# A change to a kernel

A Trainium2 kernel in raw Bass. Each change is traced through the code before it is run; then its result is given, and at the end why.

## The inputs

The reference program's inputs, by name, type and shape:

~~~text
x: float32 [16, 128, 128]
ctx_1024: float32 [16, 77, 128]
fside_BxSxS2_0: float32 [16, 128, 77]
mask_BxSxS2_ik1: int32 [16, 128, 77]
mask_BxS2_bf0: bool [16, 77]
mask_BxS2_bk0: bool [16, 77]
g_xattn: float32 [4]
g_ffn: float32 [4]
L0_xattn_wq_k: float32 [128, 128]
L0_xattn_wq_b: float32 [128]
L0_xattn_wk_k: float32 [128, 128]
L0_xattn_wk_b: float32 [128]
L0_xattn_wv_k: float32 [128, 128]
L0_xattn_wv_b: float32 [128]
L0_xattn_wo_k: float32 [128, 128]
L0_xattn_wo_b: float32 [128]
L0_ffn_gate_w: float32 [8, 128]
L0_ffn_w1: float32 [8, 128, 128]
L0_ffn_w2: float32 [8, 128, 128]
L1_xattn_Wq: float32 [128, 128]
L1_xattn_bq: float32 [128]
L1_xattn_Wk: float32 [128, 128]
L1_xattn_bk: float32 [128]
L1_xattn_Wv: float32 [128, 128]
L1_xattn_bv: float32 [128]
L1_xattn_Wo: float32 [128, 128]
L1_xattn_bo: float32 [128]
L1_ffn_router_w: float32 [8, 128]
L1_ffn_router_b: float32 [8]
L1_ffn_w1: float32 [8, 128, 512]
L1_ffn_b1: float32 [8, 512]
L1_ffn_w2: float32 [8, 512, 128]
L1_ffn_b2: float32 [8, 128]
L1_ffn_gamma: float32 [128]
L1_ffn_beta: float32 [128]
L2_xattn_Wq: float32 [128, 1024]
L2_xattn_bq: float32 [1024]
L2_xattn_Wk: float32 [128, 1024]
L2_xattn_bk: float32 [1024]
L2_xattn_Wv: float32 [128, 1024]
L2_xattn_bv: float32 [1024]
L2_xattn_Wo: float32 [1024, 128]
L2_xattn_bo: float32 [128]
L2_ffn_w1: float32 [512, 128]
L2_ffn_b1: float32 [512]
L2_ffn_w2: float32 [128, 512]
L2_ffn_b2: float32 [128]
L3_xattn_ln_g: float32 [128]
L3_xattn_ln_b: float32 [128]
L3_xattn_Wq: float32 [128, 512]
L3_xattn_Wkv: float32 [128, 1024]
L3_xattn_Wo: float32 [512, 128]
L3_ffn_Wr: float32 [128, 8]
L3_ffn_W1: float32 [8, 128, 512]
L3_ffn_b1: float32 [8, 512]
L3_ffn_W2: float32 [8, 512, 128]
L3_ffn_b2: float32 [8, 128]
~~~

## The kernel

This version passes the check below. Parts that the changes do not touch are left out, as marked.

~~~python
from contextlib import ExitStack
import concourse.bass as bass
from concourse import mybir
F32 = mybir.dt.float32
BF16 = mybir.dt.bfloat16
F16 = mybir.dt.float16
FP8 = mybir.dt.float8e4
U8 = mybir.dt.uint8
I32 = mybir.dt.int32
ALU = mybir.AluOpType
ACT = mybir.ActivationFunctionType
AXX = mybir.AxisListType.X
NB, S, D, K2 = 16, 128, 128, 77
EPS = 1e-5
# ... lines 15 to 20 left out
NCOLS = 62
# ... lines 22 to 24 left out
KF_ID, KF_HM, KF_VM, KF_TRI, KF_IOTA, KF_MH = 0, 128, 144, 152, 216, 224
NKF = 228
KB_ID, KB_NEG, KB_ONE, KB_SEL, KB_M8, KB_T8 = 0, 128, 512, 640, 1256, 1384
NKB = 1512
INS = [
    ("kf", (128, NKF), F32), ("kb", (128, NKB), BF16), ("cols", (128, NCOLS), F32), ("rows", (92, 32), F32),
    ("gates", (128, 8), F32), ("gb", (128, 256), F32), ("mrow", (1, 2 * NB * K2), U8),
    ("x", (128, NB, D), F32), ("ctxT", (128, NB * K2), F32), ("fside", (128, NB, K2), F32),
    ("mask", (128, NB, K2), I32), ("w0", (128, 4, 128), F32), ("w1", (128, 4, 128), F32),
# ... lines 34 to 38 left out
    ("wr3", (128, 8), F32), ("f3w1", (128, 8, 512), F32), ("f3w2", (128, 8, 4, 128), F32),
]
class Item:
    def __init__(self, name, stages, deps=()):
        self.name, self.stages, self.deps = name, stages, deps
def build(nc, I, out):
    ctx = ExitStack()
    with ctx:
        def sb(name, shape, dt=F32):
            return ctx.enter_context(nc.sbuf_tensor(name, shape, dt))
        def sem(name):
            return ctx.enter_context(nc.semaphore(name))
        queues = {q: [] for q in ("pe", "act", "dve", "pool", "sp")}
        done_sem = {q: sem(f"s_{q}") for q in ("pe", "act", "dve", "pool")}
        count = {q: 0 for q in queues}
        seen = {q: {} for q in queues}
        def wait(q, *tokens):
# ... lines 56 to 61 stand in the diff
                    queues[q].append(lambda e, s=s, v=v: e.wait_ge(s, v))
        def op(q, fn, *tokens):
            wait(q, *tokens)
            count[q] += 1
            queues[q].append(lambda e: fn(e).then_inc(done_sem[q], 1))
            return (done_sem[q], count[q])
        def quiet(q, fn, *tokens):
            wait(q, *tokens)
            queues[q].append(fn)
        def dma(dst, src, name, *tokens):
            wait("sp", *tokens)
            s = sem(name)
            queues["sp"].append(lambda e: e.dma_start(dst, src).then_inc(s, 16))
            return (s, 16)
        kf = sb("kf_s", [128, NKF])
        kb = sb("kb_s", [128, NKB], BF16)
        cols = sb("cols_s", [128, NCOLS])
# ... lines 79 to 88 left out
        mrow = sb("mrow_s", [1, 2, NB * K2], BF16)
        X = sb("X", [128, NB, D])
        ctxT = sb("ctxT_s", [128, NB * K2 + 4])
        R1 = sb("R1", [128, 4096])
        fside = R1[:, 0:1232].rearrange("p (b k) -> p b k", b=NB)
        maski = R1[:, 1232:2464].bitcast(I32).rearrange("p (b k) -> p b k", b=NB)
        nm = R1[:, 2464:3080].bitcast(BF16).rearrange("p (b k) -> p b k", b=NB)
        f3w1 = R1[:, :].rearrange("p (e f) -> p e f", e=8)
# ... lines 97 to 102 left out
        f1w2 = R2[:, 3584:4096].rearrange("p (a n) -> p a n", a=4)
        f3w2 = R2[:, :].rearrange("p (e a n) -> p e a n", e=8, a=4)
        w2 = sb("w2_s", [128, 3, 1024])
        w2o = sb("w2o_s", [128, 8, 128])
        f2w1 = sb("f2w1_s", [128, 512])
        f2w2 = sb("f2w2_s", [128, 4, 128])
        f2w2q = sb("f2w2q", [128, 4, 128], FP8)
        w3q = sb("w3q_s", [128, 512])
        w3kv = sb("w3kv_s", [128, 1024])
        w3o = sb("w3o_s", [128, 4, 128])
# ... lines 113 to 121 stand in the diff
        xn = sb("xn", [128, NXN, 2, 128])
        xnT = sb("xnT", [128, 4, 512])
        st = sb("st", [128, NB, 6])
        mv = sb("mv", [128, NB, 2])
        vv = sb("vv", [128, NB, 2])
        rs = sb("rs", [128, NB])
        NP = 3
        P = sb("P", [128, NP, 640])
        mx = sb("mx", [128, 4, 8])
        kk = sb("kk", [128, 2, K2])
        sm = sb("sm", [128, 8, 8])
        rec = sb("rec", [128, 8, 8])
        PT = sb("PT", [128, 2, 8, 128])
        O = sb("O", [128, 3, 512])
        oT = sb("oT", [128, 4, 4, 128])
# ... lines 137 to 157 left out
        SP = ctx.enter_context(nc.psum_tensor("SP", [128, 4, 512], F32))
        BK = ctx.enter_context(nc.psum_tensor("BK", [128, 4, 512], F32))
        ident = kf[:, KF_ID:KF_ID + 128]
        identb = kb[:, KB_ID:KB_ID + 128]
        oneb = kb[:, KB_ONE:KB_ONE + 128]
        bank_free = [None] * 4
        turn = [0]
        def bank():
            i = turn[0] % 4
            turn[0] += 1
            t = bank_free[i]
            bank_free[i] = "taken"
            assert t != "taken"
            return i, t
        L = {}
# ... lines 173 to 195 left out
        T_rows = []
# ... lines 197 to 201 left out
        T_nm = op("pool", lambda e: e.tensor_scalar(nm, maski, -1.0, 1.0, ALU.mult, ALU.add), L["mask"])
# ... lines 203 to 213 left out
        XT = {}
# ... lines 215 to 217 left out
        def ln(src, dsts, tiles, tokens, double=False, free=()):
            a, b = tiles[0], tiles[-1] + 1
            ts = []
            for i, t in enumerate(tiles):
                ts.append(op("dve", lambda e, i=i, t=t: e.bn_stats(st[:, t, :], src[i]), *tokens[i]))
            for i, t in enumerate(tiles):
                tt = op("dve", lambda e, t=t: e.bn_aggr(mv[:, t, :], st[:, t, :]), ts[i])
            tp = op("pool", lambda e: e.tensor_scalar(vv[:, a:b, 0], mv[:, a:b, 1], EPS, None, ALU.add), tt)
            tp = op("pool", lambda e: e.tensor_tensor(rs[:, a:b], vv[:, a:b, 0], kf[:, KF_MH:KF_MH + b - a],
                                                      ALU.pow), tp, L["kf"])
            if double:
                tp = op("pool", lambda e: e.tensor_tensor(vv[:, a:b, 0], rs[:, a:b], rs[:, a:b], ALU.mult), tp)
                tp = op("pool", lambda e: e.tensor_tensor(vv[:, a:b, 1], vv[:, a:b, 0], mv[:, a:b, 1], ALU.mult), tp)
                tp = op("pool", lambda e: e.tensor_scalar(vv[:, a:b, 0], vv[:, a:b, 1], EPS, None, ALU.add), tp)
                tp = op("pool", lambda e: e.tensor_tensor(vv[:, a:b, 1], vv[:, a:b, 0],
                                                          kf[:, KF_MH:KF_MH + b - a], ALU.pow), tp)
                tp = op("pool", lambda e: e.tensor_tensor(rs[:, a:b], rs[:, a:b], vv[:, a:b, 1], ALU.mult), tp)
            def apply():
                for i, t in enumerate(tiles):
                    tt = op("dve", lambda e, i=i, t=t: e.tensor_scalar(
# ... lines 238 to 242 left out
        def xn_slots(n):
# ... lines 244 to 246 left out
            fr = xn_free[a:a + n]
# ... lines 248 to 258 left out
        def to_T(src, n, tok, affine=False, dst=None):
            bk, fr = bank()
            for i in range(n):
                f = (lambda e, i=i: e.transpose(BK[:, bk, 128 * i:128 * i + 128], src[i], ident))
                if i < n - 1:
                    quiet("pe", f, tok, fr, L["kf"])
                else:
                    tp = op("pe", f, tok, fr, L["kf"])
            if dst is not None:
                te = op("act", lambda e: e.copy(dst, BK[:, bk, 0:128 * n]), tp)
                bank_free[bk] = te
                return None, te, tp
            s, sfr = xt_slot()
            if affine:
                te = op("act", lambda e: e.activation(xnT[:, s, 0:128 * n], BK[:, bk, 0:128 * n], ACT.Identity,
                                                      bias=cols[:, C_LNB:C_LNB + 1], scale=cols[:, C_LNG:C_LNG + 1]),
                        tp, sfr, L["cols"])
            else:
                te = op("act", lambda e: e.copy(xnT[:, s, 0:128 * n], BK[:, bk, 0:128 * n]), tp, sfr)
            bank_free[bk] = te
            return s, te, tp
        def mms(out_ap, pairs, first, *tokens, last_quiet=False, start=True):
            n = len(pairs)
            for i, (a, b) in enumerate(pairs):
                f = (lambda e, a=a, b=b, i=i: e.matmul(out_ap, a, b, start=(start and i == 0), stop=(i == n - 1),
                                                       skip_group_check=True))
                if i < n - 1 or last_quiet:
                    quiet("pe", f, *tokens)
                else:
                    t = op("pe", f, *tokens)
            return None if last_quiet else t
        CFG = [
            dict(l=0, H=16, dh=8, nblk=1, scale=1.0, W="w0", bv=R_L0BV, bo=R_L0BO, gate=0, step=0),
            dict(l=1, H=16, dh=8, nblk=1, scale=8 ** -0.5, W="w1", bv=R_L1BV, bo=R_L1BO, gate=1, step=2),
            dict(l=2, H=16, dh=64, nblk=8, scale=0.125, W="w2", bv=R_L2BV, bo=R_L2BO, gate=2, step=4),
            dict(l=3, H=8, dh=64, nblk=4, scale=0.125, W="w3", bv=None, bo=None, gate=3, step=6),
        ]
        slot_k = {}
        slot_v = {}
# ... lines 298 to 304 stand in the diff
            l, H, dh, nblk = c["l"], c["H"], c["dh"], c["nblk"]
            HD = H * dh
            w = {}
            sl = prep_n[0] % 2
            prep_n[0] += 1
            c.setdefault("slot", {})[p] = sl
            t0, t1 = 2 * p, 2 * p + 1
            Wq, Wk, Wv = {
                0: (w0[:, 0, :], w0[:, 1, :], w0[:, 2, :]), 1: (w1[:, 0, :], w1[:, 1, :], w1[:, 2, :]),
                2: (w2[:, 0, :], w2[:, 1, :], w2[:, 2, :]), 3: (w3q[:], w3kv[:, 0:512], w3kv[:, 512:1024])}[l]
            lw = {0: (L["w0"],), 1: (L["w1"],), 2: (L["w2"],), 3: (L["w3q"], L["w3kv"])}[l]
            cq = {0: None, 1: C_L1BQ, 2: C_L2BQ, 3: None}[l]
            ck = {0: C_L0BK, 1: C_L1BK, 2: C_L2BK, 3: None}[l]
            def s0():
                a, fr = xn_slots(1)
                w["xn"] = a
                w["t"] = ln([X[:, t, :] for t in (t0, t1)], [xn[:, a, i, :] for i in range(2)], [t0, t1],
                            [(XT[c["step"], t],) for t in (t0, t1)], double=(l == 3), free=fr)
            def s0b():
                w["t"] = w["t"]()
            def s1():
                a = w["xn"]
                w["s"], w["t"], tp = to_T([xn[:, a, i, :] for i in range(2)], 2, w["t"], affine=(l == 3))
                xn_free[a] = tp
            def s2():
                s = w["s"]
                fr = slot_k.get(sl, ())
                slot_k[sl] = []
                for j0 in range(0, nblk, 2):
                    nj = min(2, nblk - j0)
                    bk, bf = bank()
                    for j in range(j0, j0 + nj):
                        tq = mms(BK[:, bk, 256 * (j - j0):256 * (j - j0) + 256],
                                 [(Wq[:, 128 * j:128 * j + 128], xnT[:, s, 0:256])], True, w["t"], bf, *lw)
                    for j in range(j0, j0 + nj):
                        src = BK[:, bk, 256 * (j - j0):256 * (j - j0) + 256]
                        d = qT[:, sl, j, :]
                        if l == 0:
                            te = op("act", lambda e, d=d, src=src: e.activation(
                                d, src, ACT.Identity, bias=l0bqs[:, 0:1], scale=8 ** -0.5), tq, T_bqs, *fr)
                        elif cq is None:
                            te = op("act", lambda e, d=d, src=src: e.copy(d, src), tq, *fr)
                        else:
                            te = op("act", lambda e, d=d, src=src, j=j: e.activation(
                                d, src, ACT.Identity, bias=cols[:, cq + j:cq + j + 1]), tq, L["cols"], *fr)
                    bank_free[bk] = te
                xt_free[s] = tq
                w["tq"] = te
                for j0 in range(0, nblk if l > 1 else 0, 3):
                    nj = min(3, nblk - j0)
                    bk, bf = bank()
                    for j in range(j0, j0 + nj):
# ... lines 357 to 377 stand in the diff
                        bk, bf = bank()
                        pairs = [(ctxT[:, K2 * (2 * p + b):K2 * (2 * p + b) + K2], Wv[:, n0:n0 + n])]
                        if c["bv"] is not None:
                            pairs.append((kb[0:3, KB_ONE:KB_ONE + K2],
# ... lines 382 to 391 stand in the diff
            l = c["l"]
            wk, wv = (w0[:, 1, :], w0[:, 2, :]) if l == 0 else (w1[:, 1, :], w1[:, 2, :])
            lw = L["w0"] if l == 0 else L["w1"]
            ck = C_L0BK if l == 0 else C_L1BK
            def s0():
                bk, bf = bank()
                t = mms(BK[:, bk, 0:K2], [(wk, ctxT[:, K2 * b:K2 * b + K2])], True, bf, L["ctxT"], lw)
                te = op("act", lambda e: e.activation(kk[:, b % 2, :], BK[:, bk, 0:K2], ACT.Identity,
                                                      bias=cols[:, ck:ck + 1]), t, L["cols"],
                        *km_free.get(b % 2, ()))
                bank_free[bk] = te
                te = op("pool", lambda e: e.tensor_tensor(
                    KM[:, b % 2, :, :], kk[:, b % 2, :].unsqueeze(1).broadcast_to([128, 16, K2]),
                    kf[:, KF_HM:KF_HM + 16].unsqueeze(2).broadcast_to([128, 16, K2]), ALU.mult), te, L["kf"])
                c.setdefault("tkm", {})[b] = te
                km_free[b % 2] = []
            def s1():
                for u, (k0, k1) in enumerate(((0, 48), (48, 80))):
                    tc = op("act", lambda e, u=u, k0=k0, k1=k1: e.copy(
                        oT[:, 2 * (b % 2) + u, 1:1 + (k1 - k0) // 16, :].rearrange("p c n -> p (c n)").rearrange(
                            "p (k h) -> p k h", h=8),
                        ctxT[:, K2 * b + k0:K2 * b + k1].unsqueeze(2).broadcast_to([128, k1 - k0, 8])),
                        L["ctxT"], T_cz, c8_free.get(b % 2))
                for c0, nc_ in ((0, 4), (4, 1)):
                    bk, bf = bank()
                    for i in range(nc_):
                        lhs = oT[:, 2 * (b % 2) + (c0 + i) // 3, 1 + (c0 + i) % 3, :]
                        quiet("pe", lambda e, bk=bk, lhs=lhs, i=i: e.matmul(
                            BK[:, bk, 128 * i:128 * i + 128], lhs, wv, start=(i == 0), stop=False,
                            skip_group_check=True), bf, tc, lw)
                    t = op("pe", lambda e, bk=bk, nc_=nc_: e.matmul(
                        BK[:, bk, 0:128 * nc_], kb[0:3, KB_ONE:KB_ONE + 128],
                        rows3[:, c["bv"]:c["bv"] + 128].unsqueeze(1).broadcast_to([3, nc_, 128]), start=False,
                        stop=True, skip_group_check=True), L["kb"], *T_rows)
                    c8_free[b % 2] = t
                    for a in range(2):
                        te = op("dve", lambda e, a=a, bk=bk, c0=c0, nc_=nc_: e.tensor_tensor(
                            VB[:, b % 4, a, c0:c0 + nc_, 0:64].rearrange("p c (h d) -> p c h d", h=8),
                            BK[:, bk, 0:128 * nc_].rearrange("p (c a h d) -> p a c h d", c=nc_, a=2, h=8)[:, a],
                            kf[:, KF_VM:KF_VM + 8].unsqueeze(1).unsqueeze(3).broadcast_to([128, nc_, 8, 8]),
                            ALU.mult), t, L["kf"], *vb_free.get(b % 4, ()))
                    bank_free[bk] = te
                vb_free[b % 4] = []
# ... lines 435 to 440 stand in the diff
        m3T_free = {}
        O_free = {}
        oT_free = {}
        def att_item(c, b, half, nhalf):
            l, H, dh, nblk = c["l"], c["H"], c["dh"], c["nblk"]
            p, bi = b // 2, b % 2
            w = {}
            n = att_n[0]
            att_n[0] += 1
            sbk = n % 2
            Sv = SP[:, 2 * sbk:2 * sbk + 2, 0:4 * K2]
# ... lines 452 to 474 stand in the diff
                    slot_k[1 - sl] = [*slot_k.get(1 - sl, ()), w["ts"]]
                w["tsc"] = w["ts"]
                for k2 in range(2):
                    o = SP[:, 2 * sbk + k2, 0:4 * K2].rearrange("p (h k) -> p h k", h=4)
                    if l == 0:
                        for q in range(3):
                            w["ts"] = op("pe", lambda e, o=o, q=q: e.matmul(
                                o, kb[:, KB_NEG + 128 * q:KB_NEG + 128 * q + 128],
                                nm[:, b, :].unsqueeze(1).broadcast_to([128, 4, K2]), start=False, stop=True,
                                skip_group_check=True), T_nm, w["tsc"])
                    elif l in (1, 3):
                        w["ts"] = op("pe", lambda e, o=o: e.matmul(
                            o, kb[0:1, KB_ONE:KB_ONE + 128],
                            mrow[:, l // 2, K2 * b:K2 * b + K2].unsqueeze(1).broadcast_to([1, 4, K2]),
                            start=False, stop=True, skip_group_check=True), T_mrow, w["tsc"])
                w["last0"] = w["ts"]
            def a2():
                sv4 = Sv.rearrange("p a (h k) -> p a h k", h=4)
                t = op("dve", lambda e: e.tensor_reduce(
                    mx[:, mi, :].rearrange("p (a h) -> p a h", a=2), sv4, AXX, ALU.max, negate=True), w["ts"])
                mb = mx[:, mi, :].rearrange("p (a h) -> p a h", a=2)
                for k2 in range(2):
                    dst = (P[:, pi, 0:616].rearrange("p (k a h) -> p a h k", a=2, h=4) if dh == 8 else
                           P[:, pi, 0:616].rearrange("p (a h k) -> p a h k", a=2, h=4))[:, k2]
                    t = op("dve", lambda e, k2=k2, dst=dst: e.tensor_tensor(
                        dst, sv4[:, k2], mb[:, k2].unsqueeze(2).broadcast_to([128, 4, K2]), ALU.add),
                        t if k2 == 0 else None, *P_free.get(pi, ()))
                S_free[sbk] = t
                w["t"] = t
            def a12():
                a1()
                a2()
            def a4():
                w["te"] = op("act", lambda e: e.activation(
                    P[:, pi, 0:616], P[:, pi, 0:616], ACT.Exp, scale=c["scale"]), w["t"])
            def a5():
                w["tp"] = w["te"]
                if l == 1:
                    w["tsum"] = w["te"]
                    return
                pv = (P[:, pi, 0:616].rearrange("p (k h) -> p h k", h=8) if dh == 8
                      else P[:, pi, 0:616].rearrange("p (h k) -> p h k", h=8))
# ... lines 517 to 522 stand in the diff
                        P[:, pi, 0:616].rearrange("p (k h) -> p k h", h=8),
                        fside[:, b, :].unsqueeze(2).broadcast_to([128, K2, 8]),
                        ALU.mult), t, L["fside"])
            def a6():
                if dh == 8:
                    for c0, nc_ in ((0, 4), (4, 1)):
                        bk, bf = bank()
                        for j in range(nc_):
                            t = op("pe", lambda e, j=j, bk=bk, c0=c0: e.transpose(
                                BK[:, bk, 128 * j:128 * j + 128], P[:, pi, 128 * (c0 + j):128 * (c0 + j) + 128],
                                ident), w["tp"], bf, L["kf"], T_pz)
                        te = op("act", lambda e, bk=bk, c0=c0, nc_=nc_: e.copy(
                            PT[:, ti, c0:c0 + nc_, :].rearrange("p c q -> p (c q)"), BK[:, bk, 0:128 * nc_]),
                            t, *PT_free.get(ti, ()))
                        bank_free[bk] = te
# ... lines 538 to 543 stand in the diff
                        t = op("pe", lambda e, j=j, k2=k2, bk=bk: e.transpose(
                            BK[0:K2, bk, 128 * j:128 * j + 128],
                            P[:, pi, K2 * (4 * k2 + j):K2 * (4 * k2 + j) + K2], ident),
# ... lines 547 to 557 stand in the diff
            def a7():
                sl = c["slot"][p]
                bk, bf = bank()
                oi = n % 3
                if dh == 8:
                    nn = 64 if l == 0 else 72
                    t = mms(BK[:, bk, 0:nn], [(PT[:, ti, i, :], VB[:, b % 4, half, i, 0:nn]) for i in range(5)],
                            True, w["te0"], bf, c["tvb"][b], T_vm)
                    vb_free[b % 4].append(t)
                    slot_v[0] = [*slot_v.get(0, ()), t]
# ... lines 568 to 621 stand in the diff
                if nhalf == 2 and half == 0:
                    return
                us = (c["held"].pop(b) if nhalf == 2 else []) + w["u"]
                bk, bf = bank()
                if dh == 64:
                    wo = w2o if l == 2 else w3o
                    pairs = [(u[0], wo[:, i, :]) for i, u in enumerate(us)]
                    lw = (L["w2o"],) if l == 2 else (L["w3o"],)
                else:
                    wsb = w0h if l == 0 else w1h
                    lw = (T_w0h,) if l == 0 else (T_w1h,)
# ... lines 633 to 639 stand in the diff
                    X[:, b, :], BK[:, bk, 0:128], gt[:, c["gate"]:c["gate"] + 1], X[:, b, :], ALU.mult, ALU.add),
# ... lines 641 to 647 stand in the diff
        T_w1h = dma(w1h[:], I["w1"][:, 3, :].rearrange("(a p) n -> p a n", a=2), "d_w1h")
        hT_free = {0: (T_mrow,)}
        hT_n = [0]
        def h_slot():
            i = hT_n[0] % 2
            hT_n[0] += 1
            fr = hT_free.get(i, ())
            assert fr != "taken"
            hT_free[i] = "taken"
            return i, fr
        def ffn_head(w, step, g, dst=None):
            tiles = list(range(4 * g, 4 * g + 4))
            def s0():
                a, fr = xn_slots(2)
                w["xn"] = a
                w["v"] = [xn[:, a + i // 2, i % 2, :] for i in range(4)]
                w["t"] = ln([X[:, t, :] for t in tiles], w["v"], tiles, [(XT[step, t],) for t in tiles], free=fr)
            def s0b():
                w["t"] = w["t"]()
            def s1():
                w["s"], w["t"], w["tp"] = to_T(w["v"], 4, w["t"], dst=dst)
            return [s0, nop, s0b], s1, tiles
        gatein = {}
        def route_item(g):
            w = {}
            keep = qT[:, g % 2, 2 + 2 * (g // 2):4 + 2 * (g // 2), :].rearrange("p a n -> p (a n)")
            s0, s1, tiles = ffn_head(w, 1, g, dst=keep)
            a, b = 4 * g, 4 * g + 4
            def s2():
                xn_free[w["xn"]] = xn_free[w["xn"] + 1] = w["tp"]
                bk, bf = bank()
                for i in range(4):
                    t = mms(BK[:, bk, 8 * i:8 * i + 8], [(keep[:, 128 * i:128 * i + 128], gate0[:])], True,
# ... lines 681 to 683 left out
                bank_free[bk] = te
                gatein[g] = (keep, w["t"])
                t = op("dve", lambda e: e.tensor_reduce(rt[:, 0, :, 0], lg[:, a:b, :], AXX, ALU.max), te)
                t = op("dve", lambda e: e.tensor_tensor(
                    lg[:, a:b, :], lg[:, a:b, :], rt[:, 0, :, 0:1].broadcast_to([128, 4, 8]), ALU.subtract), t)
# ... lines 689 to 733 left out
        def search_item():
            def s0():
# ... lines 736 to 782 left out
        def moe0_item(g):
            w = {}
            tiles = list(range(4 * g, 4 * g + 4))
            def up(h):
                def s():
                    xs, xt = gatein[g]
                    i, fr = h_slot()
# ... lines 790 to 823 left out
        def f1_item(g):
            w = {}
            s0, s1, tiles = ffn_head(w, 3, g)
            def s2():
                i, fr = h_slot()
# ... lines 829 to 856 left out
            def s5():
# ... lines 858 to 870 left out
        def f2_item(g):
            w = {}
            s0, s1, tiles = ffn_head(w, 5, g)
            def s2():
# ... lines 875 to 906 left out
        def f3_item(g):
            w = {}
            s0, s1, tiles = ffn_head(w, 7, g)
            a, b = 4 * g, 4 * g + 4
            def s2():
# ... lines 912 to 939 left out
            def up(e_):
                def s():
                    i, fr = h_slot()
                    w["h", e_] = i
                    for k in range(4):
                        bk, bf = bank()
                        t = mms(BK[:, bk, :], [(f3w1[:, e_, 128 * k:128 * k + 128], xnT[:, w["s"], :])], True,
                                w["t"], bf, L["f3w1"])
                        te = op("act", lambda e, k=k, bk=bk: e.activation(
                            hT[:, i, k, :], BK[:, bk, :], ACT.Gelu,
                            bias=cols[:, C_L3FB1 + 4 * e_ + k:C_L3FB1 + 4 * e_ + k + 1]), t, *fr)
                        bank_free[bk] = te
# ... lines 952 to 955 left out
            def down(e_):
                def s():
                    i = w["h", e_]
                    bk, bf = bank()
                    for j in range(4):
                        t = mms(BK[:, bk, 128 * j:128 * j + 128],
                                [(hT[:, i, k, 128 * j:128 * j + 128], f3w2[:, e_, k, :]) for k in range(4)]
                                + [(kb[0:3, KB_ONE:KB_ONE + 128],
                                    rows3[:, R_L3FB2 + 128 * e_:R_L3FB2 + 128 * e_ + 128])], True,
                                w["t", e_], bf, L["f3w2"])
                    for j in range(4):
                        tl = tiles[j]
                        prev = XT.get((8, tl), XT[7, tl])
                        te = op("dve", lambda e, j=j, tl=tl: e.scalar_tensor_tensor(
                            X[:, tl, :], BK[:, bk, 128 * j:128 * j + 128], wsel[:, tl, e_:e_ + 1], X[:, tl, :],
                            ALU.mult, ALU.add), t, w["w"], prev)
                        XT[8, tl] = te
                    bank_free[bk] = te
                    hT_free[i] = (t,)
                return s
            sts = [*s0, s1, s2, s3]
            seq = [up(0)]
            for e_ in range(1, 8):
                seq.append((up(e_), down(e_ - 1)))
            seq.append(down(7))
            def both(f, h):
                def s():
                    f()
                    h()
                return s
            sts += [both(*x) if isinstance(x, tuple) else x for x in seq]
            def store():
                T_out.append(dma(out[:, 4 * g:4 * g + 4, :], X[:, 4 * g:4 * g + 4, :], f"d_out{g}", XT[8, 4 * g + 3]))
            sts.append(store)
# ... lines 990 to 996 stand in the diff
        place = {k: i for i, k in enumerate(A_SEQ)}
        beside = {}
        PREP_LEAD = 5
        for l in range(4):
            for p in range(8):
                beside.setdefault(max(0, place[l, 2 * p, 0] - PREP_LEAD), []).append(prep_item(CFG[l], p))
            if l < 2:
                for b in range(NB):
                    beside.setdefault(max(0, place[l, b, 0] - 2), []).append(kv_item(CFG[l], b))
        ffn = {0: route_item, 1: f1_item, 2: f2_item, 3: f3_item}
        for l in range(4):
            for g in range(4):
                i = place[l, 4 * g + 3, 1 if l < 3 else 0] + 7
                if l == 0:
# ... lines 1011 to 1018 stand in the diff
        def ready(it, t):
            return all((d[1:] in start and start[d[1:]][0] + d[0] <= t) if isinstance(d[0], int) else
                       (d in start and start[d][0] + start[d][1] <= t) for d in it.deps)
        def add(it, t):
            start[it.name] = (t, len(it.stages))
            for k, s in enumerate(it.stages):
                plan.setdefault(t + k, []).append((it.name[0] != "A", s))
        pending = [(i, it) for i in sorted(beside) for it in beside[i]]
        att = [att_item(CFG[l], b, h, 2 if l < 3 else 1) for l, b, h in A_SEQ]
        t = i = 0
        while pending or i < len(att):
            for k, it in list(pending):
                if k <= i and ready(it, t):
                    add(it, t)
                    pending.remove((k, it))
            if i < len(att) and ready(att[i], t):
                add(att[i], t)
# ... lines 1036 to 1041 left out
        for t in T_out:
            wait("sp", t)
        block = ctx.enter_context(nc.Block())
        for name, q in (("sync", "sp"), ("gpsimd", "pool"), ("scalar", "act"), ("vector", "dve"), ("tensor", "pe")):
            def body(eng, q=q):
                for f in queues[q]:
                    f(eng)
            {"sync": block.sync, "gpsimd": block.gpsimd, "scalar": block.scalar, "vector": block.vector,
             "tensor": block.tensor}[name](body)
def kernel(**a):
# ... lines 1052 to 1057 left out
    bf = ml_dtypes.bfloat16
# ... lines 1059 to 1066 left out
    kb = np.zeros((128, NKB), np.float32)
# ... lines 1068 to 1120 left out
~~~

## The check

Each version is built for the chip and then run in the instruction-level simulator with its race detector on. The run must end, and the outputs must be finite and agree with the reference within bounds. A version can fail by a data race, a semaphore race, a deadlock, NaN or inf, wrong values, a read of memory that it has not written, or a refusal by the build. The simulator fills memory that was never written with NaN and refuses most reads of bytes that still belong to an earlier tile.

## Change 1, to the kernel above

~~~diff
--- before.py
+++ after.py
@@ -56,6 +56,9 @@
             for t in tokens:
                 if t is None:
                     continue
+                if isinstance(t, list):
+                    wait(q, *t)
+                    continue
                 s, v = t
                 if seen[q].get(id(s), 0) < v:
                     seen[q][id(s)] = v
@@ -113,9 +116,10 @@
         gate0 = sb("gate0_s", [128, 8])
         wr3 = sb("wr3_s", [128, 8])
         qT = sb("qT", [128, 2, 8, 256])
-        kT = sb("kT", [128, 2, 8, 2, K2])
+        kT = sb("kT", [128, 2464])
+        KD = [v.rearrange("p (j b a k) -> p j b a k", j=8, b=2, a=2) for v in (kT[:, :], R1[:, 0:2464])]
         V = sb("V", [128, 2, 2, 1024])
-        KM = kT[:, :, :, :, :].rearrange("p s j b k -> p (s j b k)").rearrange("p (s h k) -> p s h k", s=2, h=16)
+        KM = kT[:, :].rearrange("p (s h k) -> p s h k", s=2, h=16)
         VB = V[:, :, :, :].rearrange("p s b n -> p (s b n)")[:, 0:2880].rearrange(
             "p (s a c n) -> p s a c n", s=4, a=2, c=5)
         NXN = 6
@@ -298,7 +302,7 @@
         prep_n = [0]
         att_n = [0]
         def head_at(c, bk2, j):
-            return bk2 * 4 + j if c["dh"] == 8 else 2 * j + bk2
+            return bk2 * 4 + j
         def nop():
             pass
         def prep_item(c, p):
@@ -357,21 +361,42 @@
                         tk = mms(BK[:, bk, 154 * (j - j0):154 * (j - j0) + 154],
                                  [(Wk[:, 128 * j:128 * j + 128], ctxT[:, 154 * p:154 * p + 154])], True,
                                  bf, L["ctxT"], *lw)
-                    for j in range(j0, j0 + nj):
-                        src = BK[:, bk, 154 * (j - j0):154 * (j - j0) + 154].rearrange("p (b k) -> p b k", b=2)
-                        if ck is None:
-                            te = op("dve", lambda e, j=j, src=src: e.tensor_copy(kT[:, sl, j, :, :], src),
-                                    tk, *fr)
-                        else:
-                            te = op("dve", lambda e, j=j, src=src: e.tensor_scalar(
-                                kT[:, sl, j, :, :], src, cols[:, ck + j:ck + j + 1], None, ALU.add),
-                                tk, L["cols"], *fr)
+                    kd, jb = KD[sl if l == 2 else 0], 0 if l == 2 else 4 * sl
+                    te = []
+                    for a in range(2):
+                        eng = "dve" if a == 0 else "act"
+                        for j in range(j0, j0 + (nj if ck is not None else 1)):
+                            m = 1 if ck is not None else nj
+                            src = BK[64 * a:64 * a + 64, bk, 154 * (j - j0):154 * (j - j0 + m)].rearrange(
+                                "p (j b k) -> p j b k", j=m, b=2)
+                            d = kd[64 * a:64 * a + 64, jb + j:jb + j + m, :, a, :]
+                            if ck is None:
+                                f = (lambda e, d=d, src=src: e.tensor_copy(d, src)) if a == 0 else (
+                                    lambda e, d=d, src=src: e.copy(d, src))
+                            else:
+                                bias = cols[64 * a:64 * a + 64, ck + j:ck + j + 1]
+                                f = (lambda e, d=d, src=src, bias=bias: e.tensor_scalar(
+                                    d, src, bias, None, ALU.add)) if a == 0 else (
+                                    lambda e, d=d, src=src, bias=bias: e.activation(
+                                        d, src, ACT.Identity, bias=bias))
+                            t = op(eng, f, tk, L["cols"], w.get("kz"), *fr)
+                        te.append(t)
                     bank_free[bk] = te
-                c.setdefault("tqk", {})[p] = (w["tq"], te)
+                if l < 2:
+                    te = [te]
+                c.setdefault("tqk", {})[p] = (w["tq"], *te)
+            def kz():
+                s1()
+                if l == 2 and p < 2:
+                    for a in range(2):
+                        w["kz"] = op("dve", lambda e, a=a: e.memset(
+                            KD[sl][64 * a:64 * a + 64, :, :, 1 - a, :], 0.0), XT[1, 15], T_nm, *slot_k.get(sl, ()))
             def s5():
                 fr = slot_v.get(sl, ())
                 slot_v[sl] = []
-                tt = []
+                tz = None
+                if l == 2 and p < 2:
+                    tz = op("dve", lambda e: e.memset(V[64:128, sl, :, :], 0.0), *fr)
                 for b in range(2):
                     for n0 in range(0, HD, 512):
                         n = min(512, HD - n0)
@@ -382,10 +407,10 @@
                                           rows3[:, c["bv"] + n0:c["bv"] + n0 + n]))
                         tv = mms(BK[0:K2, bk, 0:n], pairs, True, bf, L["ctxT"], L["kb"], *lw, *T_rows)
                         te = op("act", lambda e, b=b, n0=n0, n=n, bk=bk: e.copy(
-                            V[0:K2, sl, b, n0:n0 + n], BK[0:K2, bk, 0:n]), tv, *fr)
+                            V[0:K2, sl, b, n0:n0 + n], BK[0:K2, bk, 0:n]), tv, tz, *fr)
                         bank_free[bk] = te
                 c.setdefault("tv", {})[p] = te
-            return Item(("P", l, p), [s0, nop, s0b, s1, s2] + ([nop, s5] if l > 1 else []),
+            return Item(("P", l, p), [s0, nop, s0b, kz, s2] + ([nop, s5] if l > 1 else []),
                         ([("F", l - 1, p // 2)] if l else []) + ([(-1, "A", 1, 15, 1)] if l == 2 else []))
         km_free, vb_free, c8_free = {}, {}, {}
         def kv_item(c, b):
@@ -435,6 +460,7 @@
                 c.setdefault("tvb", {})[b] = te
             return Item(("KV", l, b), [s0, s1])
         S_free = [None, None]
+        pt_zeroed = set()
         P_free = {}
         PT_free = {}
         mx_free = {}
@@ -452,23 +478,22 @@
             pi, ti, mi, m3i, ri = n % NP, n % 2, n % 4, n % 3, n % 8
             def a1():
                 sl = c["slot"][p]
-                toks = (c["tqk"][p][0], S_free[sbk], L["kb"], c["tkm"][b] if dh == 8 else c["tqk"][p][1])
+                toks = (c["tqk"][p][0], S_free[sbk], L["kb"], *((c["tkm"][b],) if dh == 8 else c["tqk"][p][1:]))
                 assert S_free[sbk] != "taken"
                 S_free[sbk] = "taken"
-                for j in range(1 if dh == 8 else 4):
-                    for k2 in range(2):
-                        if dh == 8:
-                            lhs = qT[:, sl, 0, 128 * bi:128 * bi + 128]
-                            rhs = KM[:, b % 2, 8 * half + 4 * k2:8 * half + 4 * k2 + 4, :]
-                            o = SP[:, 2 * sbk + k2, 0:4 * K2]
-                        else:
-                            blk = 4 * half + j
-                            lhs = qT[64 * k2:64 * k2 + 64, sl, blk, 128 * bi:128 * bi + 128]
-                            rhs = kT[64 * k2:64 * k2 + 64, sl, blk, bi, :]
-                            o = SP[:, 2 * sbk + k2, K2 * j:K2 * j + K2]
-                        f = (lambda e, o=o, lhs=lhs, rhs=rhs, j=j: e.matmul(
-                            o, lhs, rhs, start=(j == 0), stop=True, skip_group_check=True))
-                        w["ts"] = op("pe", f, *toks)
+                for j in range(2 if dh == 8 else 4):
+                    if dh == 8:
+                        lhs = qT[:, sl, 0, 128 * bi:128 * bi + 128]
+                        rhs = KM[:, b % 2, 8 * half + 4 * j:8 * half + 4 * j + 4, :]
+                        o = SP[:, 2 * sbk + j, 0:4 * K2]
+                    else:
+                        blk = 4 * half + j
+                        lhs = qT[:, sl, blk, 128 * bi:128 * bi + 128]
+                        rhs = (KD[sl][:, blk, bi] if l == 2 else KD[0][:, 4 * sl + blk, bi]).rearrange(
+                            "p a k -> p (a k)")
+                        o = SP[:, 2 * sbk + j // 2, 2 * K2 * (j % 2):2 * K2 * (j % 2) + 2 * K2]
+                    w["ts"] = op("pe", lambda e, o=o, lhs=lhs, rhs=rhs, st=(dh == 8 or j % 2 == 0): e.matmul(
+                        o, lhs, rhs, start=st, stop=True, skip_group_check=True), *toks)
                 slot_k[sl].append(w["ts"])
                 if dh == 8:
                     km_free[b % 2].append(w["ts"])
@@ -517,6 +542,9 @@
                 t = op("dve", lambda e: e.tensor_reduce(sm[:, ri, :], pv, AXX, ALU.add), w["te"])
                 w["tr"] = op("dve", lambda e: e.reciprocal(rec[:, ri, :], sm[:, ri, :]), t)
                 w["tsum"] = t
+                if dh == 64:
+                    w["tp"] = op("pool", lambda e: e.tensor_tensor(
+                        pv, pv, rec[:, ri, :].unsqueeze(2).broadcast_to([128, 8, K2]), ALU.mult), w["tr"])
                 if l == 0:
                     w["tp"] = op("pool", lambda e: e.tensor_tensor(
                         P[:, pi, 0:616].rearrange("p (k h) -> p k h", h=8),
@@ -538,6 +566,10 @@
                     P_free[pi] = (t, w["tsum"])
                     w["te0"] = w["te1"] = te
                     return
+                tz = None
+                if ti not in pt_zeroed:
+                    pt_zeroed.add(ti)
+                    tz = op("dve", lambda e: e.memset(PT[64:128, ti, :, :], 0.0), *PT_free.get(ti, ()))
                 for k2 in range(2):
                     bk, bf = bank()
                     for j in range(4):
@@ -547,11 +579,7 @@
                             w["tp"], bf, L["kf"])
                     src = BK[0:K2, bk, :]
                     d = PT[0:K2, ti, 4 * k2:4 * k2 + 4, :].rearrange("p h q -> p (h q)")
-                    if True:
-                        te = op("act", lambda e, d=d, src=src: e.copy(d, src), t, *PT_free.get(ti, ()))
-                        w["te0"] = te
-                    else:
-                        te = op("dve", lambda e, d=d, src=src: e.tensor_copy(d, src), t, *PT_free.get(ti, ()))
+                    te = op("act", lambda e, d=d, src=src: e.copy(d, src), t, tz, *PT_free.get(ti, ()))
                     bank_free[bk] = te
                 P_free[pi] = (t, w["tsum"])
                 w["te1"] = te
@@ -568,54 +596,47 @@
                     slot_v[1] = [*slot_v.get(1, ()), t]
                     if l == 1:
                         w["tr"] = op("dve", lambda e: e.reciprocal(rec[:, ri, :], BK[:, bk, 64:72]), t)
-                for i in range(8 if dh == 64 else 0):
-                    k2, j = i // 4, i % 4
-                    h = head_at(c, k2, j)
-                    hh = 8 * half + h
-                    t = op("pe", lambda e, i=i, h=h, hh=hh, bk=bk: e.matmul(
-                        BK[:, bk, dh * h:dh * h + dh], PT[0:K2, ti, i, :], V[0:K2, sl, bi, dh * hh:dh * hh + dh],
-                        start=True, stop=True, skip_group_check=True), w["te0"], w["te1"], bf, c["tv"][p])
                 PT_free[ti] = (t,)
-                if dh == 64:
-                    slot_v[sl].append(t)
-                ov = O[:, oi, 0:8 * dh]
-                src = BK[:, bk, 0:8 * dh]
-                rv = rec[:, ri, :]
-                if dh == 64:
-                    ov = ov.rearrange("p (j a d) -> p a j d", a=2, d=dh)
-                    src = src.rearrange("p (j a d) -> p a j d", a=2, d=dh)
-                    rv = rv.rearrange("p (a j) -> p a j", a=2).unsqueeze(3).broadcast_to([128, 2, 4, dh])
-                else:
-                    ov = ov.rearrange("p (h d) -> p h d", d=dh)
-                    src = src.rearrange("p (h d) -> p h d", d=dh)
-                    rv = rv.unsqueeze(2).broadcast_to([128, 8, dh])
-                te = op("dve", lambda e: e.tensor_tensor(ov, src, rv, ALU.mult), t, w["tr"],
-                        *O_free.get(oi, ()))
+                te = op("dve", lambda e: e.tensor_tensor(
+                    O[:, oi, 0:64].rearrange("p (h d) -> p h d", d=dh),
+                    BK[:, bk, 0:64].rearrange("p (h d) -> p h d", d=dh),
+                    rec[:, ri, :].unsqueeze(2).broadcast_to([128, 8, dh]), ALU.mult), t, w["tr"],
+                    *O_free.get(oi, ()))
                 bank_free[bk] = te
                 w["to"] = te
+            def a7w():
+                sl = c["slot"][p]
+                ui = n % 4
+                te = []
+                for a in range(2):
+                    bk, bf = bank()
+                    for j in range(4):
+                        t = op("pe", lambda e, a=a, j=j, bk=bk: e.matmul(
+                            BK[:, bk, 128 * j:128 * j + 128],
+                            V[:, sl, bi, 128 * (4 * half + j):128 * (4 * half + j) + 128], PT[:, ti, 2 * j + a, :],
+                            start=True, stop=True, skip_group_check=True), w["te1"], bf, c["tv"][p])
+                    r = slice(64 * a, 64 * a + 64)
+                    o, src = oT[r, ui, :, :].rearrange("p a n -> p (a n)"), BK[r, bk, :]
+                    te.append(op("act", lambda e, o=o, src=src: e.copy(o, src), t, *oT_free.get(ui, ())) if a == 0
+                              else op("dve", lambda e, o=o, src=src: e.tensor_copy(o, src), t,
+                                      *oT_free.get(ui, ())))
+                    bank_free[bk] = te[-1]
+                PT_free[ti] = (t,)
+                slot_v[sl].append(t)
+                w["u"] = [(oT[:, ui, j, :], tuple(te), ui) for j in range(4)]
+                if nhalf == 2 and half == 0:
+                    c.setdefault("held", {})[b] = w["u"]
             def a8():
                 oi = n % 3
                 bk, bf = bank()
-                if dh == 64:
-                    ui = n % 4
-                    for j in range(4):
-                        t = op("pe", lambda e, j=j, bk=bk: e.transpose(
-                            BK[:, bk, 128 * j:128 * j + 128], O[:, oi, 128 * j:128 * j + 128], ident),
-                            w["to"], bf)
-                    te = op("act", lambda e: e.copy(oT[:, ui, :, :].rearrange("p a n -> p (a n)"), BK[:, bk, :]),
-                            t, *oT_free.get(ui, ()))
-                    w["u"] = [(oT[:, ui, j, :], te, ui) for j in range(4)]
-                    if nhalf == 2 and half == 0:
-                        c.setdefault("held", {})[b] = w["u"]
-                else:
-                    ui = n % 4
-                    t = op("pe", lambda e, bk=bk: e.transpose(BK[0:64, bk, 0:128], O[:, oi, 0:64], ident),
-                           w["to"], bf)
-                    te = op("act", lambda e: e.copy(oT[0:64, ui, 0, :], BK[0:64, bk, 0:128]), t,
-                            *oT_free.get(ui, ()))
-                    w["u"] = [(oT[0:64, ui, 0, :], te, ui)]
-                    if half == 0:
-                        c.setdefault("held", {})[b] = w["u"]
+                ui = n % 4
+                t = op("pe", lambda e, bk=bk: e.transpose(BK[0:64, bk, 0:128], O[:, oi, 0:64], ident),
+                       w["to"], bf)
+                te = op("act", lambda e: e.copy(oT[0:64, ui, 0, :], BK[0:64, bk, 0:128]), t,
+                        *oT_free.get(ui, ()))
+                w["u"] = [(oT[0:64, ui, 0, :], (te,), ui)]
+                if half == 0:
+                    c.setdefault("held", {})[b] = w["u"]
                 bank_free[bk] = te
                 O_free[oi] = (t,)
             def a9():
@@ -633,7 +654,7 @@
                     pairs = [(u[0], wsb[:, i, :]) for i, u in enumerate(us)]
                 if c["bo"] is not None:
                     pairs.append((kb[0:3, KB_ONE:KB_ONE + 128], rows3[:, c["bo"]:c["bo"] + 128]))
-                t = mms(BK[:, bk, 0:128], pairs, True, *[u[1] for u in us], bf, *lw, L["kb"], *T_rows)
+                t = mms(BK[:, bk, 0:128], pairs, True, *[t for u in us for t in u[1]], bf, *lw, L["kb"], *T_rows)
                 for u in us:
                     oT_free[u[2]] = (t,)
                 te = op("dve", lambda e: e.scalar_tensor_tensor(
@@ -641,7 +662,7 @@
                     t, T_gt, XT[c["step"], b])
                 bank_free[bk] = te
                 XT[c["step"] + 1, b] = te
-            return Item(("A", l, b, half), [a12, a4, a5, a6, a7, a8, a9], [(PREP_LEAD, "P", l, p)] + ([(2, "KV", l, b)] if l < 2 else []))
+            return Item(("A", l, b, half), [a12, a4, a5, a6] + ([a7, a8, a9] if dh == 8 else [a7w, a9]), [(PREP_LEAD, "P", l, p)] + ([(2, "KV", l, b)] if l < 2 else []))
         w0h = sb("w0h", [64, 2, 128])
         w1h = sb("w1h", [64, 2, 128])
         T_w0h = dma(w0h[:], I["w0"][:, 3, :].rearrange("(a p) n -> p a n", a=2), "d_w0h")
@@ -990,7 +1011,7 @@
             return Item(("F", 3, g), sts, [("A", 3, 4 * g + i, 0) for i in range(4)] + ([("F", 3, g - 1)] if g else []))
         T_out = []
         def load3a():
-            L["f3w1"] = dma(f3w1, I["f3w1"], "d_f3w1", XT[1, 15], T_nm)
+            L["f3w1"] = dma(f3w1, I["f3w1"], "d_f3w1", XT[5, 15])
         def load3b():
             L["f3w2"] = dma(f3w2, I["f3w2"], "d_f3w2", XT[4, 15])
         A_SEQ = [(l, b, h) for l in range(4) for b in range(NB) for h in range(2 if l < 3 else 1)]
@@ -1011,8 +1032,9 @@
                     i = min(i, place[1, 0, 0])
                 beside.setdefault(min(i, len(A_SEQ)), []).append(ffn[l](g))
         i = place[1, 0, 0]
-        beside.setdefault(i, []).extend([search_item(), Item(("load3a",), [load3a], [("A", 0, 15, 1)])]
+        beside.setdefault(i, []).extend([search_item()]
                                         + [moe0_item(g) for g in range(4)])
+        beside.setdefault(place[3, 0, 0], []).append(Item(("load3a",), [load3a], [("A", 2, 15, 1)]))
         beside.setdefault(place[2, 8, 0], []).append(
             Item(("load3b",), [load3b], [("F", 1, g) for g in range(4)]))
         start, plan = {}, {}
~~~

### Trace

1. The diff, hunk by hunk.
 - `wait` unpacks list tokens.
 - `kT` becomes flat [128, 2464]. `KD` gives views (j 8, b 2, a 2, k 77) of `kT` and of `R1[:, 0:2464]`, where `fside` and `maski` live.
 - `head_at` becomes natural order.
 - K eviction is split: DVE takes rows 0-63, ACT rows 64-127, of one BK bank.
 - New `kz` memsets the other halves of `KD[sl]`; `s5` memsets V[64:128].
 - Scores use K=128 and 154 columns, with new start flags.
 - `a5` adds a Pool multiply by `rec`; `a6` adds a PT[64:128] memset.
 - `a7w` replaces `a7` and `a8` for dh=64: two BK banks, straight into `oT`.
 - `a9` flattens token tuples. The dh=64 item shrinks from 7 stages to 6.
 - `load3a` moves behind `("A", 2, 15, 1)` and XT[5, 15].

2. Tokens. `bank_free[bk] = te` may now hold a list of two. It returns as `bf`, goes into `mms` and then `wait`, where `isinstance(t, list)` recurses. For l<2 the K loop does not run, `te` is the ACT token, and `te = [te]` gives `tqk = (tq, te)`. For l>=2 `tqk` has three entries, and `a1` spreads `[1:]`. The last DVE and last ACT tokens cover the earlier groups on their strict FIFO queues. Closed.

3. K shapes. The `kT` size is 2·8·2·77 = 2464, so there is no growth. For l=2, j0 = 0, 3, 6 with nj 3, 3, 2. There `ck` is set, m=1, src is [64,1,2,77] and d is `kd[rows, j:j+1, :, a, :]`, the same shape. For l=3, j0 = 0, 3 with nj 3, 1. One instruction with m=nj reads 154·m columns into [64,m,2,77]. With sl=1, jb=4, and j=3 lands on block 7, the last one. Shapes fit.

4. One bank, two readers. Can DVE and ACT collide on BK bank `bk`? DVE starts at partition 0 and ACT at 64, each with 64 rows, so they hold quadrants 0-1 and 2-3. The Trainium skill's PSUM page says that different quadrants of one bank run clean even with two engines at once. The next PE write there waits for both tokens through the list. No conflict by that rule.

5. Who last used `KD[0]` before the memset? `KM` of layer 1. The last score matmul of each layer 1 item goes into `slot_k[sl]`, and the line `slot_k[1 - sl] = [*slot_k.get(1 - sl, ()), w["ts"]]` adds it to the other. P(2,0) has dep `(-1, "A", 1, 15, 1)`, so it starts no earlier than start(A)-1. `kz` is stage 3, at start(A)+2 or later, while `a12` was emitted at start(A). So `slot_k[0]` holds the last reader. `s2` comes a stage later, takes the same tokens and passes `w.get("kz")`, so the ACT writes of rows 64-127 follow both memsets. Closed.

6. `KD[1]` over `fside` and `maski`. The memset waits XT[1, 15] and T_nm. `maski` is read by T_nm. `fside` is read by the layer 0 Pool multiply, whose token the transposes wait for (`w["tp"]`), and XT[1, 15] follows from those. The data halves, which the memset does not touch, are written only after `w["kz"]`. `nm` starts at column 2464, outside. Left-out aliases in R1 cannot matter here: the old f3w1 DMA overwrote all of R1 under the same two tokens.

7. Zeros. `memset(KD[sl][64 * a:64 * a + 64, :, :, 1 - a, :])` covers a-index 1 for rows 0-63 and a-index 0 for rows 64-127, over all j and b. Later K writes use index `a` only, so zeros last for p=2..7 and through layer 3, which reads `KD[0]` blocks 0-7. Every byte is written before the 128-row matmul.

8. Layer change 2 to 3. P(3,1) has sl=1 and writes `KD[0]` blocks 4-7, which layer 2 p=6 (sl=0) read. Its `fr` is `slot_k[1]`, not `slot_k[0]`; is the reader missed? With L = place[3,0,0], P(3,1) becomes eligible at L-3 and its `s2` is four ticks later. p=6 scores are items L-8..L-5, and p=7 scores start at L-4. So `slot_k[1]` contains at least A(2,14,0), a later PE instruction than every p=6 score. Matmuls complete in program order by the skill's TensorE page, so that wait covers them. P(3,0) writes blocks 0-3 with `slot_k[0]`. Within layer 3 the slots have disjoint blocks. The suspicion closes.

9. Scores. For blk = 4·half+j, rhs is (a k), 154 columns, placed in bank j//2 at 154·(j%2). Head 2j+a sits at position 4·(j//2)+2·(j%2)+a, natural order. start is true for j=0 and 2. For j=1 and 3 it is false, and the bits at columns 154:308 were cleared by the bank's first matmul, so they overwrite. The layer 3 mask then accumulates over 308 written columns. For dh=8, j=0,1 each start their own bank. Correct.

10. Softmax. `pv` for dh=64 is (h k), `sm` and `rec` natural order. The Pool multiply waits `w["tr"]`, which follows the reduce on DVE, so the sums are taken first. Both operands are in SBUF. The transposes wait `w["tp"]`, now the Pool token, and P_free follows them. `rec[:, ri]` returns eight items later, after P slots were recycled through those transposes. Closed.

11. PT. The first dh=64 use of each ti memsets rows 64-127 behind `PT_free`. Item n's `a6` is at t+3, while item n-2's PV stage is at t+2 or earlier, so the token is present. ACT copies rows 0-76 after `tz`. `a7w` waits `te1`, the second copy, which covers the first. Rows 77-127 are zero.

12. V. P(2,0) `s5` is stage 6, emitted at start(A(1,15,1))+5 or later, while its `a7` is at +4. `slot_v[0]` and `slot_v[1]` both collect each dh=8 PV matmul, so the memset over old `VB` bytes is ordered. ACT writes rows 0-76 after `tz`, and rows 77-127 stay zero through layer 3. No NaN times zero.

13. `a7w`. Stationary V columns 128·(4·half+j) give output rows 0-63 for head 2j and 64-127 for head 2j+1. Bank a uses PT[2j+a] and keeps rows 64a..64a+63. So `oT[:, ui, j, :]` holds heads 2j and 2j+1 transposed, what `wo[:, i, :]` takes. Four start=True matmuls in a bank cover separate columns and nothing accumulates afterwards. ACT and DVE read different banks.

14. `oT` now fills at stage 4. Item n-4, if half 0, is consumed by item n-3's `a9`: t+2 within layer 2, t+3 at the layer 1 boundary (stage 6). Both precede t+4. The c8 blocks of layer 1 were read by earlier PE instructions than `t`. `a9` waits both tokens in `u[1]`.

15. `load3a`. A(2,15,1) writes XT[5, 15] at stage 5, and the dep admits the load at start+6. All `KD[1]` readers precede it on PE. F(3,0) needs A(3,3,0) complete, so `L["f3w1"]` exists when `up` runs. On SP, load3b now stands ahead and waits only XT[4, 15]. Every token names an instruction emitted earlier, so no cycle forms.

16. Weighing. No fault was found. The riskiest new access is the P(3,1) write into `KD[0]` blocks 4-7, closed by `*fr` holding later PE scores. Next is the DVE/ACT split of one bank, closed by the quadrants. Remaining doubt rests on how the checker treats that shared bank and on unseen aliases of PT. The forecast is a pass.

Verdict before the run: it passes the check (chance of passing: 86 in 100).

### Result

The version passed the check.

## Why change 1 passed

A near version failed with a data race:

~~~text
RaceCondition: Serialization hazard (Pool instruction with Q7 core 4 writing SBUF partitions 64-79 then Pool instruction with Q7 core 0 writing SBUF partitions 64-79): the earlier instruction is Pool instruction #146 and engine Pool is only synchronized with Pool instructions through #145 when the current instruction issues; two Q7 cores both reading, or both writing, the same 16 SBUF partitions at the same time can corrupt data and hang the Pool engine (seen on trn2 hardware). Make the Pool engine wait for the earlier instruction's completion before it issues the current one.
Earlier instruction:
[cut]
~~~

From that version to this one:

~~~diff
--- before.py
+++ after.py
@@ -390,5 +390,5 @@
                 if l == 2 and p < 2:
                     for a in range(2):
-                        w["kz"] = op("pool", lambda e, a=a: e.memset(
+                        w["kz"] = op("dve", lambda e, a=a: e.memset(
                             KD[sl][64 * a:64 * a + 64, :, :, 1 - a, :], 0.0), XT[1, 15], T_nm, *slot_k.get(sl, ()))
             def s5():
@@ -397,5 +397,5 @@
                 tz = None
                 if l == 2 and p < 2:
-                    tz = op("pool", lambda e: e.memset(V[64:128, sl, :, :], 0.0), *fr)
+                    tz = op("dve", lambda e: e.memset(V[64:128, sl, :, :], 0.0), *fr)
                 for b in range(2):
                     for n0 in range(0, HD, 512):
@@ -570,5 +570,5 @@
                 if ti not in pt_zeroed:
                     pt_zeroed.add(ti)
-                    tz = op("pool", lambda e: e.memset(PT[64:128, ti, :, :], 0.0), *PT_free.get(ti, ()))
+                    tz = op("dve", lambda e: e.memset(PT[64:128, ti, :, :], 0.0), *PT_free.get(ti, ()))
                 for k2 in range(2):
                     bk, bf = bank()
~~~

The fragile place is the engine of the three new memsets that can start at partition 64: `KD[sl][64 * a:64 * a + 64, ...]` at a=1, `V[64:128, ...]` and `PT[64:128, ...]`. All are issued with `op("dve", ...)`, so no Q7 core touches them.

The near version issued them on Pool. The message states the deciding rule: two Q7 cores may not both write the same 16 partitions unless Pool waits for the earlier instruction's completion. Cores are counted from the operand's start partition. Core 4 on partitions 64-79 means a start at 0; core 0 on 64-79 means a start at 64. Pool was synchronized only through #145, so #146 could still be writing.

The message is cut before it shows the two instructions. Likely the later one is the a=1 `kz` memset, emitted before the other two, and #146 a start-0 Pool operation such as one from `ln`. The near memset's tokens covered readers of its own bytes, not every earlier Pool instruction.

The printed Pool compute operations that remain, including the new `pv` multiply by `rec`, use all 128 partitions from 0, so each core keeps its own 16. The memsets still carry their tokens, and the writes after them wait for `w.get("kz")` or `tz`. Chip behaviour of this version: not run.

The trace in hindsight. The forecast was right. Steps 5, 7, 11 and 12 decided the data side: zeros land after old readers and before the new writes, and every row of the 128-row matmuls is written. Recounted: 2·8·2·77 = 2464; P(3,1) eligible at L-3; `oT` reads at t+2 or t+3, fill at t+4. What no step did was ask which engine may write from partition 64; step 10 checked the new Pool multiply only for order and memory, not for its start partition. The pass settles, for the checker only, the doubt on the DVE/ACT split of a bank and the one on aliases of PT. Step 6 leaned in part on left-out aliases in R1, bounded by the old f3w1 DMA.

To carry over. When a change adds an instruction on a partition range that does not start at 0, check its engine: on Pool, compare the Q7 cores counted from its start with those of earlier Pool instructions not yet waited for, even if the bytes differ.
